# A change to a kernel

A Trainium2 kernel in raw Bass. Each change is traced through the code before it is run; then its result is given, and at the end why.

## The inputs

From the reference program:

~~~python
kernel_name = 'mk_metaformer_d2_conv_nchw128_r4_ab1854'
~~~

The reference program's inputs, by name, type and shape:

~~~text
x: float32 [2, 32, 64, 64]
L0_conv_e0b0c1: float32 [32, 32, 3, 3]
L0_conv_e0b0c2: float32 [32, 32, 3, 3]
L0_conv_e0b1c1: float32 [32, 32, 3, 3]
L0_conv_e0b1c2: float32 [32, 32, 3, 3]
L0_conv_e1b0c1: float32 [32, 32, 3, 3]
L0_conv_e1b0c2: float32 [32, 32, 3, 3]
L0_conv_e1b0ds: float32 [32, 32, 1, 1]
L0_conv_e1b1c1: float32 [32, 32, 3, 3]
L0_conv_e1b1c2: float32 [32, 32, 3, 3]
L0_conv_e2b0c1: float32 [32, 32, 3, 3]
L0_conv_e2b0c2: float32 [32, 32, 3, 3]
L0_conv_e2b0ds: float32 [32, 32, 1, 1]
L0_conv_e2b1c1: float32 [32, 32, 3, 3]
L0_conv_e2b1c2: float32 [32, 32, 3, 3]
L0_conv_dec0w: float32 [32, 32, 2, 2]
L0_conv_dec1w: float32 [32, 32, 2, 2]
L0_ffn_gate_w: float32 [16, 32]
L0_ffn_gate_b: float32 [16]
L0_ffn_weight1: float32 [16, 33, 128]
L0_ffn_weight2: float32 [16, 129, 32]
L1_conv_Wv: float32 [32, 32]
L1_conv_bv: float32 [32]
L1_conv_Wom: float32 [32, 108]
L1_conv_bom: float32 [108]
L1_conv_Wo: float32 [32, 32]
L1_conv_gamma: float32 [32]
L1_conv_beta: float32 [32]
L1_conv_Wc: float32 [32, 32]
L1_ffn_gate_w: float32 [16, 32]
L1_ffn_gate_b: float32 [16]
L1_ffn_weight1: float32 [16, 33, 128]
L1_ffn_weight2: float32 [16, 129, 32]
~~~

## The kernel

This version passes the check below. Parts that the changes do not touch are left out, as marked.

~~~python
# ... lines 1 to 3 stand in the diff
from concourse import mybir
F32 = mybir.dt.float32
I32 = mybir.dt.int32
ALU = mybir.AluOpType
ACT = mybir.ActivationFunctionType
AX_X = mybir.AxisListType.X
NI, C, HW = 2, 32, 64
R = 4
NY = HW // R
COLS = NI * NY * HW
BANK = 512
NQ = COLS // BANK
EXP, TOPK, HID = 16, 8, 128
TOK = 1024
LOW = -3.0e38
# ... lines 19 to 31 stand in the diff
S2 = ["e1b0c1", "e2b0c1"]
DS = ["e1b0ds", "e2b0ds"]
DEC = ["dec0w", "dec1w"]
RAW3 = (len(S1) + len(S2)) * 288
RAWN = RAW3 + 2 * 32 + 2 * 128
def columns(*sizes):
    at, out = 0, {}
    for name, n in sizes:
        out[name] = (at, at + n)
        at += n
    return out, at
CONST, NCONST = columns(
# ... lines 44 to 49 stand in the diff
    def put(name, a):
        lo, hi = CONST[name]
        t[:a.shape[0], lo:hi] = a
    p = np.arange(128)
    put("ident", np.eye(128))
    put("chan_mean", (p[:, None] // 32 == p[None] // 32) / 32.0)
# ... lines 56 to 66 left out
    put("half", np.tile(np.eye(2).reshape(1, 4), (128, 1)))
    put("eps6", np.full((128, 1), 1e-6))
    put("eps5", np.full((128, 1), 1e-5))
    j = np.arange(108) % 27
    k = j % 9
    put("tapoff", np.where(j < 9, k % 3 - 1, np.where(j < 18, k // 3 - 1, 0))[:, None])
    ys = YS0 + np.arange(2 * NYP)
# ... lines 74 to 79 stand in the diff
    put("xhigh", np.tile(xs[::XC] - 1, (128, 1)))
    return t
def metaformer_kernel(nc, x, convw, gate_w, gate_b, w1, w2, w2b, wv, bv, wom, bom, wo, gamma, beta,
                      wct, consts, out, taps=None):
    with ExitStack() as ctx:
        def sb(name, shape, dt=F32):
            return ctx.enter_context(nc.sbuf_tensor(name, shape, dt))
        def sem(name):
            return ctx.enter_context(nc.semaphore(name))
        planes = nc.dram_tensor("planes", [NI * G * PLANE], F32, kind="Internal").ap()
        om_dram = nc.dram_tensor("om_dram", [108, NI, NY, R * HW], F32, kind="Internal").ap()
        smp_dram = nc.dram_tensor("smp_dram", [NI * G * NY, R * CG * HW], F32, kind="Internal").ap()
        short_dram = nc.dram_tensor("short_dram", [128, COLS], F32, kind="Internal").ap()
        X = sb("X", [128, COLS])
        cst = sb("cst", [128, NCONST])
        Wv_bd = sb("Wv_bd", [128, 128])
# ... lines 96 to 106 stand in the diff
        def const(name, parts=128):
# ... lines 108 to 113 stand in the diff
        Ew = area(9152, 512)
        Dw = area(30736, 1024)
        A = [area(10176 + i * 2376, 2376).rearrange("p (n y x) -> p n y x", n=NI, y=NY + 2) for i in range(3)]
        B = [area(26000 + i * 680, 680).rearrange("p (n y x) -> p n y x", n=NI, y=10) for i in range(3)]
        D = [area(28040 + i * 216, 216).rearrange("p (n y x) -> p n y x", n=NI, y=6) for i in range(3)]
# ... lines 119 to 121 left out
        U = area(23296, COLS)
# ... lines 123 to 143 left out
        dxy = area(0, 3 * TAPS)
        dx, dy, mk = (area(i * TAPS, TAPS) for i in range(3))
        hx = area(6912, XC * TAPS).rearrange("p (j t) -> p j t", j=XC)
        ay = area(29952, 2 * TAPS).rearrange("p (h t) -> p h t", h=2)
# ... lines 148 to 153 stand in the diff
        psW = ctx.enter_context(nc.psum_tensor("psW", [128, 2, BANK], F32))
        T0 = ctx.enter_context(nc.psum_tensor("T0", [128, BANK], F32))
        T1 = ctx.enter_context(nc.psum_tensor("T1", [128, BANK], F32))
        x_in, cst_in, raw_in, small_in = sem("x_in"), sem("cst_in"), sem("raw_in"), sem("small_in")
        ffn_in = sem("ffn_in")
        zeroed, planes_zero = sem("zeroed"), sem("planes_zero")
        borders = sem("borders")
        w_zero, w_ready, t_ready = sem("w_zero"), sem("w_ready"), sem("t_ready")
        bd_ready = sem("bd_ready")
# ... lines 163 to 168 left out
        f_top, f_ex, f_cand, f_ct, f_pack = sem("f_top"), sem("f_ex"), sem("f_cand"), sem("f_ct"), sem("f_pack")
        f_back, f_msk, f_max, f_rest = sem("f_back"), sem("f_msk"), sem("f_max"), sem("f_rest")
        f_exp, f_exp2, f_den, f_rden, f_dif, f_p = (sem("f_exp"), sem("f_exp2"), sem("f_den"), sem("f_rden"),
                                                    sem("f_dif"), sem("f_p"))
        f_pt, f_pts, f_pool, f_pooled = sem("f_pt"), sem("f_pts"), sem("f_pool"), sem("f_pooled")
        f_h, f_gelu, f_o, f_ob, f_ot, f_obs, f_y = (sem("f_h"), sem("f_gelu"), sem("f_o"), sem("f_ob"),
                                                    sem("f_ot"), sem("f_obs"), sem("f_y"))
        f_one = sem("f_one")
        d_val, d_vals, d_vst, d_om, d_oma, d_omv, d_omst, d_dxy = (
# ... lines 178 to 188 stand in the diff
            sem("d_mean"), sem("d_dev"), sem("d_varm"))
        d_std, d_sc, d_bn, d_zs, d_wc = sem("d_std"), sem("d_sc"), sem("d_bn"), sem("d_zs"), sem("d_wc")
        stored = sem("stored")
        def bank(t, q):
            return t[:, q * BANK:(q + 1) * BANK]
        def inner(t, n, y0, ny, step=1, dx=0, w=None, r0=0, r1=128):
# ... lines 195 to 197 left out
        CONVS = [("e0b0c1", A[0], A[1], None, None, 64), ("e0b0c2", A[1], A[2], A[0], None, 64),
# ... lines 199 to 203 left out
        CHUNKS = []
# ... lines 205 to 212 left out
        def chunk_out(eng, j):
            _, _, who, n = CHUNKS[j]
# ... lines 215 to 222 left out
        def psum_view(j, size):
            n, y0, ny = chunk_view(size, CHUNKS[j][1])
# ... lines 225 to 235 left out
        def dcn_load_tiles(sp, l):
# ... lines 237 to 239 left out
            for n in range(NI):
                for g in range(G):
                    at = (n * G + g) * PLANE - YS0 * CG * PCOLS - X0
                    dst = bass.AP(planes.tensor, at, [[PCOLS, 32], [R * CG * PCOLS, NY], [1, HW]])
# ... lines 244 to 257 left out
        def load_ffn(sp, f):
            if f == 1:
                sp.wait_ge(d_smp, 2 * NQ)
            sp.dma_start(W1s, w1[f].rearrange("e d h -> d e h")).then_inc(ffn_in, 16)
            sp.dma_start(W2s, w2[f, :, 0:HID].rearrange("e h o -> h e o")).then_inc(ffn_in, 16)
            sp.dma_start(W2b, w2b[f]).then_inc(ffn_in, 16)
            sp.dma_start(gb, bass.AP(gate_b.tensor, f * EXP, [[0, 8], [1, EXP], [1, 1]])).then_inc(ffn_in, 16)
# ... lines 265 to 289 stand in the diff
            return regs
        @block.sync
        def _(sp):
            sp.dma_start(cst[:, :], consts).then_inc(cst_in, 16)
            for n in range(NI):
                for r in range(R):
                    src = bass.AP(x.tensor, n * C * HW * HW + r * HW, [[HW * HW, C], [R * HW, NY], [1, HW]])
                    sp.dma_start(X[32 * r:32 * r + 32, n * 1024:(n + 1) * 1024].rearrange(
                        "p (y x) -> p y x", x=HW), src).then_inc(x_in, 16)
# ... lines 299 to 308 left out
            sp.dma_start(vecs[:, 1:2], bass.AP(gamma.tensor, 0, [[0, R], [1, C], [1, 1]])).then_inc(small_in, 16)
            sp.dma_start(vecs[:, 2:3], bass.AP(beta.tensor, 0, [[0, R], [1, C], [1, 1]])).then_inc(small_in, 16)
            sp.dma_start(vecs[0:108, 3:4], bass.AP(bom.tensor, 0, [[1, 108], [1, 1]])).then_inc(small_in, 16)
            load_ffn(sp, 0)
            pairs, chunks = counters(sp)
            for l in range(2):
                if l == 0:
# ... lines 316 to 321 stand in the diff
                def load_bands(cx, iy, nch, done):
                    for h in range(2):
                        sp.wait_ge(v_free[h], done + 1)
                        for ng in range(NI * G):
                            src = bass.AP(planes.tensor, (iy * 2 + h) * (CG * PCOLS) + cx * XC + ng * PLANE,
                                          [[R * CG * PCOLS, NY], [PCOLS, R * CG], [1, WB]])
                            sp.dma_start(Vt[16 * ng:16 * ng + 16, h], src).then_inc(v_loaded[h], 16)
# ... lines 329 to 340 left out
            for q in range(NQ):
                sp.wait_ge(x_upd, 3 * NQ + q + 1)
                n, half = divmod(q, 2)
                for r in range(R):
                    dst = bass.AP(out.tensor, n * C * HW * HW + half * 8 * R * HW + r * HW,
# ... lines 346 to 350 left out
        def _(pool):
# ... lines 352 to 378 left out
            pool.wait_ge(w_ready, made[0])
            pool.memset(zeros, 0.0).then_inc(zeroed, 1)
            pool.wait_ge(zeroed, 1)
# ... lines 382 to 391 stand in the diff
            act.wait_ge(w_zero, 1)
            act.wait_ge(raw_in, 16 * R)
            for r in range(R):
                lo, hi = max(r - 1, 0), min(r + 2, R)
                src = raw3[32 * r:32 * r + 32, 0:len(S1), :, lo - r + 1:hi - r + 1, :]
                act.activation(T3[32 * r:32 * r + 32, :, :, 32 * lo:32 * hi].rearrange("p v k m -> p (v k) m"),
# ... lines 398 to 432 left out
        def unet_pe(pe):
# ... lines 434 to 436 left out
            for j, (i, q, _, _) in enumerate(CHUNKS):
                name, src, _, _, ds_src, size = CONVS[i]
# ... lines 439 to 444 left out
                n, y0, ny = chunk_view(size, q)
                ps = psum_view(j, size)
                if name in S1:
                    v, first = S1.index(name), True
                    for k in range(3):
                        pe.matmul(ps, T3[:, v, k, :], inner(src, n, y0 + 1, ny, 1, k), start=first, stop=False,
                                  skip_group_check=True)
                        first = False
                    for k in range(3):
                        pe.matmul(ps[0:32], raw3[96:128, v, k, 2, :], inner(src, n, y0, ny, 1, k, r0=96),
                                  start=False, stop=False, skip_group_check=True, tile_position=(96, 0))
                        mm = pe.matmul(ps[96:128], raw3[0:32, v, k, 0, :],
                                       inner(src, n, y0 + 2, ny, 1, k, r1=32), start=False, stop=True,
                                       skip_group_check=True, tile_position=(0, 96))
                    if ds_src is not None:
                        pe.wait_ge(w_ready, W_ALL)
                        u = 0 if size == 32 else 1
                        for b in range(2):
                            mm = pe.matmul(ps, E3[:, u, b, :], inner(ds_src, n, 1 + b, ny, 2, 1, size),
                                           start=False, stop=True, skip_group_check=True)
                else:
# ... lines 466 to 471 left out
                    for k in range(3):
                        mm = pe.matmul(ps[0:32], raw3[96:128, len(S1) + v, k, 2, :],
                                       inner(src, n, 0, ny, 2, k, size, r0=96), start=False, stop=True,
                                       skip_group_check=True, tile_position=(96, 0))
                mm.then_inc(conv_sum, 1)
            chunk_out(pe, len(CHUNKS) - 1)
            for h in range(2):
                for l in range(2):
                    o = bank(psA, 0).rearrange("p (n y a x b) -> p n y a x b", n=NI, y=4, a=2, b=2)[:, :, :, h, :, l]
                    for n in range(NI):
                        mm = pe.matmul(o[:, n], D3[:, 0, h, l, :], inner(D[2], n, 1, 4, 1, 1)[:, 0],
# ... lines 483 to 485 left out
            for q in range(NQ):
                n, half = divmod(q, 2)
                for h in range(2):
                    for l in range(2):
                        o = bank(psA, q).rearrange("p (y a x b) -> p y a x b", y=4, a=2, b=2)[:, :, h, :, l]
                        mm = pe.matmul(o, D3[:, 1, h, l, :], inner(B[0], n, 1 + 4 * half, 4, 1, 1)[:, 0],
                                       start=True, stop=True, skip_group_check=True)
                mm.then_inc(up_sum, 1)
        def unet_act(act):
            for j, (i, q, who, _) in enumerate(CHUNKS):
                if who != "act":
                    continue
                _, _, dst, _, _, size = CONVS[i]
# ... lines 499 to 564 left out
        OB = FX[:, 396:460].rearrange("p (h o) -> p h o", h=2)
        def ffn_pe(pe, f):
# ... lines 567 to 615 left out
            for e in range(EXP):
                mm = pe.matmul(T1[0:32, 2 * e:2 * e + 2], W2s[:, e, :], hid[:, 2 * e:2 * e + 2], start=True,
# ... lines 618 to 622 left out
            for q in range(NQ):
                for h in range(2):
                    for r in range(R):
                        o = psA[32 * r:32 * r + 32, q * BANK + h * 256:q * BANK + h * 256 + 256]
                        mm = pe.matmul(o.rearrange("p (b t) -> p b t", b=2), OB[32 * q:32 * q + 32, h, :],
# ... lines 628 to 648 left out
        def ffn_dve(dve, f):
# ... lines 650 to 714 left out
            for n in range(NI):
                ins = dve.tensor_tensor(
                    o[:, n], T1[0:32, 0:32].rearrange("p (e n) -> p n e", n=NI)[:, n:n + 1].broadcast_to([32, 4, EXP]),
                    W2b.rearrange("p (q e) -> p q e", q=1).broadcast_to([32, 4, EXP]), ALU.add)
            ins.then_inc(f_ob, 1)
            dve.wait_ge(f_ot, f + 1)
            for h in range(2):
                ins = dve.tensor_scalar(OB[:, h, :], T0[:, 0:32], const("parity")[:, h:h + 1], None, ALU.mult)
            ins.then_inc(f_obs, 1)
# ... lines 724 to 730 stand in the diff
                    pe.wait_ge(ln_out, 2 * NQ + q + 1)
                else:
                    pe.wait_ge(d_bn, q + 1)
                if q == 0:
                    pe.wait_ge(bd_ready, 4)
                pe.matmul(bank(psA, q), Wv_bd[:, :], bank(src, q), start=True, stop=True).then_inc(d_val, 1)
            for r in range(R):
                for q in range(NQ):
# ... lines 739 to 741 left out
                    pe.matmul([psW[:, 0], psW[:, 1], T0, T1][k % 4][0:108, :], Wom_r[32 * r:32 * r + 32, :],
                              bank(src, q)[32 * r:32 * r + 32, :], start=True, stop=True,
                              tile_position=(32 * r, 0)).then_inc(d_om, 1)
            pe.wait_ge(z_bank, l + 1)
# ... lines 746 to 771 stand in the diff
                    pe.wait_ge(d_smp, NQ * (l + 1))
                pe.matmul(bank(psA, q), Wo_bd[:, :], bank(VAL, q), start=True, stop=True).then_inc(d_wo, 1)
            pe.wait_ge(d_agg, l + 1)
            pe.matmul(T0[:, 0:1], const("row_mean"), small[:, 8:9], start=True, stop=True).then_inc(d_mean, 1)
            pe.wait_ge(d_dev, 3 * l + 3)
            pe.matmul(T1[:, 0:1], const("row_mean"), small[:, 10:11], start=True, stop=True).then_inc(d_varm, 1)
# ... lines 778 to 781 left out
        def dcn_act(act, l, pairs, chunks, abses):
# ... lines 783 to 798 left out
            act.wait_ge(d_rng, l + 1)
            def hat(dst, src, shift, done):
                act.activation(dst, src, ACT.Abs, bias=shift).then_inc(hat_abs, 1)
# ... lines 802 to 816 stand in the diff
            act.wait_ge(d_sc, 4 * l + 4)
            for q in range(NQ):
                if l == 0:
                    act.activation(bank(T2, q), bank(psA, q), ACT.Relu, bias=small[:, 14:15],
                                   scale=small[:, 13:14]).then_inc(d_bn, 1)
# ... lines 822 to 828 stand in the diff
                dve.tensor_tensor(Wv_bd[:, :].rearrange("p (g r c) -> p g r c", g=G, r=R),
                                  raw1[:, 0, :].rearrange("p (g r c) -> p g r c", g=G, r=1).broadcast_to(
                                      [128, G, R, CG]),
                                  rs.rearrange("p (g r c) -> p g r c", g=1, c=1).broadcast_to([128, G, R, CG]),
                                  ALU.mult).then_inc(bd_ready, 1)
# ... lines 834 to 841 left out
            for k in range(1, R * NQ, 2):
                r, q = divmod(k, NQ)
                dve.wait_ge(d_om, 16 * l + k + 1)
                dve.tensor_scalar(OMs[:, q // 2, q % 2 * 8:q % 2 * 8 + 8, r, :],
                                  [psW[:, 0], psW[:, 1], T0, T1][k % 4][0:108, :].rearrange(
# ... lines 847 to 919 stand in the diff
                dve.wait_ge(d_wo, NQ * l + q + 1)
                dve.bn_stats(stats[:, q, :], bank(psA, q)).then_inc(d_st, 1)
            dve.wait_ge(d_st, NQ * (l + 1))
            dve.bn_aggr(small[:, 8:10], stats[:, :, :]).then_inc(d_agg, 1)
            dve.wait_ge(d_mean, l + 1)
            dve.tensor_tensor(small[:, 12:13], small[:, 8:9], T0[:, 0:1], ALU.subtract).then_inc(d_dev, 1)
            dve.wait_ge(d_dev, 3 * l + 1)
            dve.tensor_tensor(small[:, 12:13], small[:, 12:13], small[:, 12:13], ALU.mult).then_inc(d_dev, 1)
# ... lines 928 to 938 left out
            if l == 1:
                dve.wait_ge(d_shld, 16)
                for q in range(NQ):
                    dve.wait_ge(d_bn, NQ + q + 1)
                    dve.tensor_tensor(bank(Zt, q), bank(Zt, q), bank(SHT, q), ALU.add).then_inc(d_zs, 1)
                for q in range(NQ):
                    dve.wait_ge(d_wc, q + 1)
                    dve.tensor_tensor(bank(X, q), bank(X, q), bank(psA, q), ALU.add).then_inc(x_upd, 1)
        LN_FOR = [(0, x_loaded, "eps6"), (1, x_updated(0), "eps5"), (2, x_updated(1), "eps6"),
                  (3, x_updated(2), "eps5")]
# ... lines 949 to 962 stand in the diff
        def _(act):
            act.wait_ge(cst_in, 16)
            pairs, chunks = counters(act)
            abses = act.alloc_register("abses_run")
            act.reg_mov(abses, 0)
# ... lines 968 to 973 left out
            for l in range(2):
                dcn_act(act, l, pairs, chunks, abses)
            ln_act(act, 3, "eps5")
            ffn_act(act, 1)
# ... lines 978 to 984 stand in the diff
                dve.memset(t[:, :, 1:ny - 1, 0:w:w - 1], 0.0).then_inc(borders, 1)
            ln_dve(dve, 0, X, x_loaded,
                   lambda q: inner(A[0], q // 2, 1 + q % 2 * 8, 8, 1, 1)[:, 0])
            unet_dve(dve)
            ln_dve(dve, 1, X, x_updated(0), lambda q: bank(U, q))
# ... lines 990 to 996 stand in the diff
    def a(name):
        return np.asarray(inputs[name])
    w3 = np.stack([a("L0_conv_" + n) for n in S1 + S2])
    w3 = w3.transpose(2, 0, 4, 3, 1)[:, :, :, ::-1, :].reshape(C, RAW3)
    ds = np.stack([a("L0_conv_" + n)[:, :, 0, 0] for n in DS]).transpose(2, 0, 1).reshape(C, 64)
# ... lines 1002 to 1004 left out
    def planes(t):
        off = t[:, :, 0:18].reshape(-1, G, K, 2).transpose(0, 1, 3, 2).reshape(-1, G, 18)
# ... lines 1007 to 1037 left out
~~~

## The check

Each version is built for the chip and then run in the instruction-level simulator with its race detector on. The run must end, and the outputs must be finite and agree with the reference within bounds. A version can fail by a data race, a semaphore race, a deadlock, NaN or inf, wrong values, a read of memory that it has not written, or a refusal by the build. The simulator fills memory that was never written with NaN and refuses most reads of bytes that still belong to an earlier tile. The race detector takes semaphore waits and drains, with what follows from them, as order. Queue order serves between TensorE's matmuls and transposes, except in the row-tile case below; on another engine it does not order a compute instruction's write after an earlier compute instruction's read, whatever the distance. It also counts as data races, when nothing orders them, two engines on one PSUM bank and 32-partition quadrant, reads included; two matmuls from different row tiles of one tiling mode into one bank and quadrant; and two Pool instructions in which different Q7 cores both read or both write the same 16 partitions, the cores being counted from each operand's start partition. A wait on an engine's compute instruction covers its earlier compute instructions. Most reads of SBUF or PSUM bytes last written under another tensor's name are refused, padding included.

## Change 1, to the kernel above

~~~diff
--- before.py
+++ after.py
@@ -1,3 +1,4 @@
+import itertools
 from contextlib import ExitStack
 import numpy as np
 import concourse.bass as bass
@@ -19,13 +20,16 @@
 G, K, CG = 4, 9, 8
 TAPS = K * R * HW
 XC, NXC, X0 = 10, 13, -65
-NYP, YS0 = 66, -66
+NYP, YS0 = 64, -64
+XP = XC // 2
+TRI = 3 * R * HW
 PROWS = 2 * NYP + HW
 PCOLS = XC * NXC + HW
 WB = HW + XC - 1
 PLANE = PROWS * CG * PCOLS
-STEPS = 2 * XC
-FOLD = 3
+TAPS_FULL = (9, 1, 4)
+TAPS_TWO = (6, 2, 2)
+LEAD = 2
 ZERO = NI * G * PLANE // (128 * 4)
 BN_S = float(1.0 / np.sqrt(1.0 + 0.001))
 S1 = ["e0b0c1", "e0b0c2", "e0b1c1", "e0b1c2", "e1b0c2", "e1b1c1", "e1b1c2", "e2b0c2", "e2b1c1", "e2b1c2"]
@@ -44,6 +48,8 @@
     ("ident", 128), ("chan_mean", 128), ("row_mean", 128), ("same_expert", 128), ("to_expert", 32),
     ("from_expert", 128), ("quarter", 4), ("parity", 2), ("rowsel", 4), ("colsel", 4), ("half", 4),
     ("eps6", 1), ("eps5", 1), ("tapoff", 1), ("ytab", 2 * NYP), ("xtab", XC * NXC),
+    ("yabove", 2 * NYP), ("ybelow", 2 * NYP), ("xabove", XP * NXC), ("xbelow", XP * NXC), ("taprow", 3),
+    ("fromend", XP * NXC), ("fromstart", XP * NXC),
     ("ylow", NYP), ("yhigh", NYP), ("xlow", NXC), ("xhigh", NXC))
 def constants():
     t = np.zeros((128, NCONST), np.float32)
@@ -74,6 +80,14 @@
     xs = X0 + np.arange(XC * NXC)
     put("ytab", np.tile(-ys, (128, 1)))
     put("xtab", np.tile(-xs, (128, 1)))
+    sp, xp = np.concatenate([ys[0::2], ys[1::2]]), xs[::2]
+    put("yabove", np.tile(-sp - 1, (9, 1)))
+    put("ybelow", np.tile(sp - 1, (9, 1)))
+    put("xabove", np.tile(-xp - 2, (9, 1)))
+    put("xbelow", np.tile(xp - 1, (9, 1)))
+    put("taprow", np.arange(9)[:, None] // 3 == np.arange(3)[None])
+    put("fromend", np.tile(XP - np.arange(XP * NXC) % XP, (128, 1)))
+    put("fromstart", np.tile(np.arange(XP * NXC) % XP + 1, (128, 1)))
     put("ylow", np.tile(-(ys[::2] + 2), (128, 1)))
     put("yhigh", np.tile(ys[::2] - 1, (128, 1)))
     put("xlow", np.tile(-(xs[::XC] + XC), (128, 1)))
@@ -96,11 +110,12 @@
         Wo_bd = sb("Wo_bd", [128, 128])
         Wc_bd = sb("Wc_bd", [128, 128])
         Wom_r = sb("Wom_r", [128, 108])
-        raw1 = sb("raw1", [128, 3, 32])
         vecs = sb("vecs", [128, 4])
         stats = sb("stats", [128, 4, 6])
         small = sb("small", [128, 16])
         ranges = sb("ranges", [1, 4], I32)
+        words = sb("words", [1, NYP * NXC], I32)
+        packed_i_sb = sb("packed_i", [NYP, NXC], I32)
         arena = sb("arena", [128, 47936])
         def area(at, n):
             return arena[:, at:at + n]
@@ -108,6 +123,7 @@
             lo, hi = CONST[name]
             return cst[0:parts, lo:hi]
         ident = const("ident")
+        raw1 = area(43360, 96).rearrange("p (w c) -> p w c", w=3)
         raw = area(0, RAWN)
         Tw = area(3776, 3840)
         Sw = area(7616, 1536)
@@ -148,6 +164,21 @@
         Pt = area(34560, 2 * TAPS).rearrange("p (h t) -> p h t", h=2)
         Mt = area(39168, 2 * 2048).rearrange("p (h t) -> p h t", h=2)
         Vt = area(43264, 2 * 32 * WB).rearrange("p (h s w) -> p h s w", h=2, w=WB)
+        hxs = area(6912, XC * TAPS)
+        ext = area(34560, 36)
+        ext_img = area(34600, 32)[0:9, :]
+        ext_g = area(34632, 16)[0:9, :].rearrange("p (i g) -> p i g", i=4)
+        cmp_y = [area(34650 + i * 512, 512)[0:9, :].rearrange("p (g s) -> p g s", g=G) for i in range(2)]
+        cmp_x = [area(35674 + i * 272, 272)[0:9, :].rearrange("p (g s) -> p g s", g=G) for i in range(2)]
+        NACT = XP * NXC + 3
+        reach = area(36220, 2 * NACT)[0:NYP, :].rearrange("p (h s) -> p h s", h=2)
+        scaled = area(36360, 2 * XP * NXC)[0:NYP, :].rearrange("p (h s) -> p h s", h=2)
+        first, last, word = (area(36500 + 2 * NXC * i, 2 * NXC)[0:NYP, :].rearrange("p (h s) -> p h s", h=2)
+                             for i in range(3))
+        kinds = area(36580, 4)[0:NYP, :].rearrange("p (i h) -> p i h", i=2)
+        packed = area(36586, NXC)[0:NYP, :]
+        rng_cmp = area(36740, 2 * (NXC + NYP))[0:1, :]
+        packed_i = packed_i_sb[:, :]
         zeros = area(36744, ZERO)
         zero_bank = area(43264, BANK)
         psA = ctx.enter_context(nc.psum_tensor("psA", [128, COLS], F32))
@@ -178,11 +209,15 @@
             sem("d_val"), sem("d_vals"), sem("d_vst"), sem("d_om"), sem("d_oma"), sem("d_omv"), sem("d_omst"),
             sem("d_dxy"))
         d_short, d_ext, d_all, d_rng, d_cmp = sem("d_short"), sem("d_ext"), sem("d_all"), sem("d_rng"), sem("d_cmp")
-        hat_abs, hx_ready, hx_free, ay_ready, ay_free, ay_masked = (
-            sem("hat_abs"), sem("hx_ready"), sem("hx_free"), sem("ay_ready"), sem("ay_free"), sem("ay_masked"))
+        d_kext, d_tr, d_reach, d_act, d_words, words_in = (sem("d_kext"), sem("d_tr"), sem("d_reach"), sem("d_act"),
+                                                           sem("d_words"), sem("words_in"))
+        hat_abs, hx_ready, hx_free, ay_ready, ay_free = (
+            sem("hat_abs"), sem("hx_ready"), sem("hx_free"), sem("ay_ready"), sem("ay_free"))
+        ay_outer, ay_middle = sem("ay_outer"), sem("ay_middle")
         v_loaded, v_free = [sem("v_loaded0"), sem("v_loaded1")], [sem("v_free0"), sem("v_free1")]
-        p_mult, p_ready, w_sum, m_ready, acc_sum = (sem("p_mult"), sem("p_ready"), sem("w_sum"), sem("m_ready"),
-                                                    sem("acc_sum"))
+        p_mult, p_part, p_ready, w_sum, m_ready, acc_sum = (
+            sem("p_mult"), sem("p_part"), sem("p_ready"), sem("w_sum"), sem("m_ready"), sem("acc_sum"))
+        v_zero = sem("v_zero")
         z_bank, acc_zero = sem("z_bank"), sem("acc_zero")
         d_smp, d_smst, d_smld, d_shld, d_wo, d_st, d_agg, d_mean, d_dev, d_varm = (
             sem("d_smp"), sem("d_smst"), sem("d_smld"), sem("d_shld"), sem("d_wo"), sem("d_st"), sem("d_agg"),
@@ -265,25 +300,52 @@
             for r in range(R):
                 sp.dma_start(graw[32 * r:32 * r + 32, :], gate_w[f]).then_inc(ffn_in, 16)
         FFN_IN = 16 * (4 + R)
-        def walk(eng, pairs, chunks, body, chunk_start=None, chunk_end=None):
+        def walk(eng, pairs, chunks, body, first=None, chunk_end=None):
             xlo = eng.value_load(ranges[0:1, 0:1], min_val=0, max_val=NXC - 1)
             xhi = eng.value_load(ranges[0:1, 1:2], min_val=1, max_val=NXC)
             ylo = eng.value_load(ranges[0:1, 2:3], min_val=0, max_val=NYP - 1)
             yhi = eng.value_load(ranges[0:1, 3:4], min_val=1, max_val=NYP)
             with eng.Fori(xlo, xhi) as cx:
                 nch = eng.snap(chunks)
-                if chunk_start is not None:
-                    chunk_start(cx, nch)
-                with eng.Fori(ylo, yhi) as iy:
-                    body(cx, iy, nch, eng.snap(pairs))
+                if first is not None:
+                    first(cx, ylo, nch, eng.snap(pairs))
                     eng.reg_add(pairs, pairs, 1)
+                def others(start):
+                    with eng.Fori(start, yhi) as iy:
+                        body(cx, iy, nch, eng.snap(pairs))
+                        eng.reg_add(pairs, pairs, 1)
+                if first is None:
+                    others(ylo)
+                else:
+                    with eng.If(ylo + 1 < yhi):
+                        others(ylo + 1)
+                        eng.nop()
                 if chunk_end is not None:
                     chunk_end()
                 eng.reg_add(chunks, chunks, 1)
             return eng.snap(pairs)
-        def counters(eng):
+        def load_word(eng, word_reg, cx, iy):
+            eng.reg_load(word_reg, words[0:1, bass.ds(iy * NXC + cx, 1)])
+            return eng.snap(word_reg)
+        def hold(eng, value, lo, hi):
+            reg = eng.alloc_register(f"held{next(held)}")
+            eng.reg_mov(reg, value)
+            return eng.snap(reg, min_val=lo, max_val=hi)
+        held = itertools.count()
+        def row_fields(eng, w, h):
+            b = 8 * h
+            return (hold(eng, (w >> b) & 7, 0, XP - 1), hold(eng, (w >> (b + 3)) & 7, 1, XP),
+                    hold(eng, (w >> (b + 6)) & 1, 0, 1), hold(eng, ((w >> (b + 7)) & 1) * TRI, 0, TRI))
+        def by_kind(eng, full, run):
+            with eng.If(full > 0):
+                run(TAPS_FULL)
+                eng.nop()
+            with eng.If(full < 1):
+                run(TAPS_TWO)
+                eng.nop()
+        def counters(eng, names=("pairs_run", "chunks_run")):
             regs = []
-            for name in ("pairs_run", "chunks_run"):
+            for name in names:
                 reg = eng.alloc_register(name)
                 eng.reg_mov(reg, 0)
                 regs.append(reg)
@@ -316,6 +378,8 @@
                     sp.wait_ge(ln_out, 3 * NQ)
                     sp.dma_start(short_dram, U).then_inc(d_short, 16)
                 dcn_load_tiles(sp, l)
+                sp.wait_ge(d_words, l + 1)
+                sp.dma_start(words[:, :], packed_i).then_inc(words_in, 16)
                 sp.wait_ge(d_vst, 128 * (l + 1))
                 sp.wait_ge(d_rng, l + 1)
                 sp.wait_ge(acc_zero, NQ * (l + 1))
@@ -382,10 +446,38 @@
             pool.dma_start(planes.rearrange("(p a w) -> p a w", p=128, a=4),
                            zeros.rearrange("p (a w) -> p a w", a=1).broadcast_to([128, 4, ZERO]))\
                 .then_inc(planes_zero, 16)
+            pairs, chunks, shifts, word_reg = counters(pool, ("pairs_run", "chunks_run", "shifts_run", "word"))
             for l in range(2):
-                pool.wait_ge(d_ext, 4 * (l + 1))
+                pool.wait_ge(d_ext, l + 1)
                 pool.partition_all_reduce(small[:, 4:8], small[:, 0:4], 128, bass.bass_isa.ReduceOp.max)\
                     .then_inc(d_all, 1)
+                pool.wait_ge(d_all, l + 1)
+                pool.wait_ge(d_rng, l + 1)
+                pool.wait_ge(words_in, 16 * (l + 1))
+                pool.sem_inc(p_ready, LEAD)
+                if l > 0:
+                    pool.reg_add(shifts, shifts, LEAD)
+                def folds(cx, iy, nch, done):
+                    w = load_word(pool, word_reg, cx, iy)
+                    for h in range(2):
+                        lo, hi, full, off = row_fields(pool, w, h)
+                        pool.wait_ge(ay_ready, done * 2 + (h + 1))
+                        pool.wait_ge(p_ready, pool.snap(shifts) + LEAD)
+                        pool.tensor_tensor(ay[:, h, TRI:2 * TRI], ay[:, h, TRI:2 * TRI], mk[:, TRI:2 * TRI],
+                                           ALU.mult).then_inc(ay_middle, 1)
+                        def run(kind):
+                            _, _, fold = kind
+                            with pool.Fori(lo, hi):
+                                n = pool.snap(shifts)
+                                pool.wait_ge(ay_middle, done * 2 + (h + 1))
+                                for i in range(2):
+                                    pool.wait_ge(p_part, n + (LEAD + i + 1))
+                                    pool.wait_ge(p_ready, n + (LEAD + i))
+                                    a, b = (Pt[:, i, o * 256:(o + fold) * 256] for o in (0, fold))
+                                    pool.tensor_tensor(a, a, b, ALU.add).then_inc(p_ready, 1)
+                                pool.reg_add(shifts, shifts, 2)
+                        by_kind(pool, full, run)
+                walk(pool, pairs, chunks, folds)
             pool.wait_ge(planes_zero, 16)
         W_ALL = 22 + 4 + 2 * R
         def banded_act(act):
@@ -724,7 +816,7 @@
             for q in range(NQ):
                 dve.wait_ge(f_y, NQ * f + q + 1)
                 dve.tensor_tensor(bank(X, q), bank(X, q), bank(psA, q), ALU.add).then_inc(x_upd, 1)
-        def dcn_pe(pe, l, pairs, chunks):
+        def dcn_pe(pe, l, pairs, chunks, shifts, word_reg):
             src = U if l == 0 else T2
             for q in range(NQ):
                 if l == 0:
@@ -746,26 +838,54 @@
             pe.wait_ge(d_vals, NQ * (l + 1))
             pe.wait_ge(d_oma, 8 * (l + 1))
             pe.wait_ge(d_omv, 8 * (l + 1))
+            pe.wait_ge(d_kext, l + 1)
+            for i in range(4):
+                mm = pe.transpose(T0[0:9, i * 128:(i + 1) * 128], ext[:, i * 9:(i + 1) * 9], ident)
+            mm.then_inc(d_tr, 1)
+            pe.wait_ge(d_reach, 2 * (l + 1))
+            for h in range(2):
+                for g in range(G):
+                    mm = pe.matmul(T1[0:NYP, h * NACT:(h + 1) * NACT], cmp_y[0][:, g, h * NYP:(h + 1) * NYP],
+                                   cmp_x[0][:, g, :], start=g == 0, stop=g == G - 1, skip_group_check=True)
+            mm.then_inc(d_act, 1)
+            pe.matmul(psW[:, 0, 0:256], ident, zero_bank[:, 0:256], start=True, stop=True, skip_group_check=True)\
+                .then_inc(w_sum, 1)
+            pe.matmul(psW[:, 1, 0:256], ident, zero_bank[:, 0:256], start=True, stop=True, skip_group_check=True)\
+                .then_inc(w_sum, 1)
             for q in range(NQ):
                 pe.matmul(bank(psA, q), ident, zero_bank, start=True, stop=True, skip_group_check=True)\
                     .then_inc(acc_zero, 1)
+            pe.wait_ge(acc_zero, NQ * (l + 1))
+            pe.sem_inc(acc_sum, 1)
+            if l > 0:
+                pe.reg_add(shifts, shifts, LEAD)
             pe.wait_ge(d_rng, l + 1)
+            pe.wait_ge(words_in, 16 * (l + 1))
+            def add_values(n, i):
+                pe.wait_ge(m_ready, n + (LEAD + i + 1))
+                for q in range(NQ):
+                    mm = pe.matmul(bank(psA, q), ident, bank(Mt[:, i % 2], q), start=False, stop=True,
+                                   skip_group_check=True)
+                mm.then_inc(acc_sum, 1)
             def sums(cx, iy, nch, done):
-                for s in range(STEPS + 1):
-                    if s < STEPS:
-                        pe.wait_ge(p_ready, done * STEPS + (s + 1))
-                        for k in range(FOLD, K):
-                            mm = pe.matmul(psW[:, s % 2, 0:256], ident, Pt[:, s % 2, k * 256:(k + 1) * 256],
-                                           start=k == FOLD, stop=k == K - 1, skip_group_check=True)
-                        mm.then_inc(w_sum, 1)
-                    if s > 0:
-                        t = s - 1
-                        pe.wait_ge(m_ready, done * STEPS + (t + 1))
-                        for q in range(NQ):
-                            mm = pe.matmul(bank(psA, q), ident, bank(Mt[:, t % 2], q), start=False, stop=True,
-                                           skip_group_check=True)
-                        mm.then_inc(acc_sum, 1)
+                w = load_word(pe, word_reg, cx, iy)
+                for h in range(2):
+                    lo, hi, full, off = row_fields(pe, w, h)
+                    def run(kind):
+                        _, _, left = kind
+                        with pe.Fori(lo, hi):
+                            n = pe.snap(shifts)
+                            for i in range(2):
+                                pe.wait_ge(p_ready, n + (LEAD + i + 1))
+                                for k in range(left):
+                                    mm = pe.matmul(psW[:, i, 0:256], ident, Pt[:, i, k * 256:(k + 1) * 256],
+                                                   start=k == 0, stop=k == left - 1, skip_group_check=True)
+                                mm.then_inc(w_sum, 1)
+                                add_values(n, i - 1)
+                            pe.reg_add(shifts, shifts, 2)
+                    by_kind(pe, full, run)
             walk(pe, pairs, chunks, sums)
+            add_values(pe.snap(shifts), -1)
             for q in range(NQ):
                 if q == 0:
                     pe.wait_ge(d_smld, 128 * (l + 1))
@@ -802,15 +922,19 @@
                 act.reg_add(abses, abses, 1)
                 act.wait_ge(hat_abs, act.snap(abses))
                 act.activation(dst, dst, ACT.Relu, bias=1.0, scale=-1.0).then_inc(done, 1)
-            def column_hats(cx, nch):
+            def row_hat(iy, h, done):
+                act.wait_ge(ay_free, done * 2 + (h + 1))
+                hat(ay[:, h, :], dy, const("ytab")[:, bass.ds(iy * 2 + h, 1)], ay_ready)
+            def first_hats(cx, iy, nch, done):
+                row_hat(iy, 0, done)
                 act.wait_ge(hx_free, nch + 1)
                 for j in range(XC):
                     hat(hx[:, j, :], dx, const("xtab")[:, bass.ds(cx * XC + j, 1)], hx_ready)
+                row_hat(iy, 1, done)
             def row_hats(cx, iy, nch, done):
                 for h in range(2):
-                    act.wait_ge(ay_free, done * 2 + (h + 1))
-                    hat(ay[:, h, :], dy, const("ytab")[:, bass.ds(iy * 2 + h, 1)], ay_ready)
-            walk(act, pairs, chunks, row_hats, column_hats)
+                    row_hat(iy, h, done)
+            walk(act, pairs, chunks, row_hats, first=first_hats)
             act.wait_ge(d_varm, l + 1)
             act.wait_ge(d_dev, 3 * l + 3)
             act.activation(small[:, 11:12], T1[:, 0:1], ACT.Sqrt, bias=const("eps5")).then_inc(d_std, 1)
@@ -822,7 +946,8 @@
                 else:
                     act.activation(bank(Zt, q), bank(psA, q), ACT.Identity, bias=small[:, 14:15],
                                    scale=small[:, 13:14]).then_inc(d_bn, 1)
-        def dcn_dve(dve, l, pairs, chunks):
+        OWN_STEPS = 37
+        def dcn_dve(dve, l, pairs, chunks, shifts, column, word_reg):
             if l == 0:
                 dve.wait_ge(small_in, 16 * (4 * R + G + 3))
                 rs, cs = const("rowsel"), const("colsel")
@@ -847,73 +972,165 @@
                                       "p (y x) -> p y x", x=HW),
                                   vecs[0:108, 3:4], None, ALU.add).then_inc(d_omv, 1)
             dve.memset(zero_bank, 0.0).then_inc(z_bank, 1)
+            own = [0]
+            def step(ins):
+                ins.then_inc(d_cmp, 1)
+                own[0] += 1
+            def settle():
+                dve.wait_ge(d_cmp, OWN_STEPS * l + own[0])
             dve.wait_ge(d_dxy, 128 * (l + 1))
             for i, (t, op) in enumerate(((dx, ALU.min), (dx, ALU.max), (dy, ALU.min), (dy, ALU.max))):
-                dve.tensor_reduce(small[:, i:i + 1], t, AX_X, op).then_inc(d_cmp, 1)
-            dve.wait_ge(d_cmp, 16 * l + 4)
+                step(dve.tensor_reduce(ext[:, i * 9:(i + 1) * 9], t.rearrange("p (k t) -> p k t", k=K), AX_X, op))
+            settle()
+            lows = ext.rearrange("p (a b k) -> p a b k", a=2, b=2)[:, :, 0, :]
+            dve.tensor_scalar(lows, lows, -1.0, None, ALU.mult).then_inc(d_kext, 1)
+            dve.wait_ge(d_kext, l + 1)
+            dve.tensor_reduce(small[:, 0:4], ext.rearrange("p (i k) -> p i k", i=4), AX_X, ALU.max)\
+                .then_inc(d_ext, 1)
+            dve.wait_ge(d_tr, l + 1)
+            step(dve.tensor_reduce(ext_img, T0[0:9, :].rearrange("p (i y) -> p i y", y=NY), AX_X, ALU.max))
+            settle()
+            e4 = ext_img.rearrange("p (i n g) -> p i n g", i=4, n=NI)
+            step(dve.tensor_tensor(ext_g, e4[:, :, 0, :], e4[:, :, 1, :], ALU.max))
+            settle()
+            ny, nx = 2 * NYP, XP * NXC
+            for out_, names, kind, w in ((cmp_y, ("yabove", "ybelow"), 2, ny), (cmp_x, ("xabove", "xbelow"), 0, nx)):
+                for i in range(2):
+                    step(dve.tensor_tensor(out_[i][:, :, 0:w],
+                                           const(names[i], 9).rearrange("p (g s) -> p g s", g=1).broadcast_to([9, G, w]),
+                                           ext_g[:, kind + i, :].rearrange("p (g s) -> p g s", s=1).broadcast_to(
+                                               [9, G, w]), ALU.is_lt))
+            step(dve.tensor_copy(cmp_x[0][:, :, nx:nx + 3],
+                                 const("taprow", 9).rearrange("p (g s) -> p g s", g=1).broadcast_to([9, G, 3])))
+            settle()
+            dve.tensor_tensor(cmp_y[0], cmp_y[0], cmp_y[1], ALU.mult).then_inc(d_reach, 1)
+            dve.tensor_tensor(cmp_x[0][:, :, 0:nx], cmp_x[0][:, :, 0:nx], cmp_x[1][:, :, 0:nx], ALU.mult)\
+                .then_inc(d_reach, 1)
+            dve.wait_ge(d_all, l + 1)
+            names = (("xlow", ALU.is_ge), ("xhigh", ALU.is_lt), ("ylow", ALU.is_ge), ("yhigh", ALU.is_lt))
+            at = [0, NXC, 2 * NXC, 2 * NXC + NYP]
+            rt = area(36700, 40)[0:1, :]
+            for i, (name, op) in enumerate(names):
+                tab = const(name, 1)
+                step(dve.tensor_scalar(rng_cmp[:, at[i]:at[i] + tab.shape[1]], tab, small[0:1, 4 + i:5 + i], None, op))
+            settle()
+            for i, (name, op) in enumerate(names):
+                step(dve.tensor_reduce(rt[:, i:i + 1], rng_cmp[:, at[i]:at[i] + const(name, 1).shape[1]], AX_X,
+                                       ALU.add))
+            settle()
             for i in range(4):
-                dve.tensor_scalar(small[:, i:i + 1], small[:, i:i + 1], -1.0 if i % 2 == 0 else 1.0, None,
-                                  ALU.mult).then_inc(d_ext, 1)
-            dve.wait_ge(d_all, l + 1)
-            fr = area(47936 - 80, 80)[0:1, :]
-            for i, (name, op) in enumerate((("xlow", ALU.is_ge), ("xhigh", ALU.is_lt), ("ylow", ALU.is_ge),
-                                            ("yhigh", ALU.is_lt))):
-                tab = const(name, 1)
-                w = tab.shape[1]
-                dve.tensor_scalar(fr[:, 0:w], tab, small[0:1, 4 + i:5 + i], None, op).then_inc(d_cmp, 1)
-                dve.wait_ge(d_cmp, 16 * l + 5 + 3 * i)
-                dve.tensor_reduce(fr[:, 70 + i:71 + i], fr[:, 0:w], AX_X, ALU.add).then_inc(d_cmp, 1)
-                dve.wait_ge(d_cmp, 16 * l + 6 + 3 * i)
                 n = NXC if i < 2 else NYP
                 lo, hi = (0.0, n - 1.0) if i % 2 == 0 else (1.0, float(n))
-                dve.tensor_scalar(fr[:, 74 + i:75 + i], fr[:, 70 + i:71 + i], lo, hi, ALU.max, ALU.min)\
-                    .then_inc(d_cmp, 1)
-                dve.wait_ge(d_cmp, 16 * l + 7 + 3 * i)
-            dve.tensor_copy(ranges[:, :], fr[:, 74:78]).then_inc(d_rng, 1)
-            dve.wait_ge(d_rng, l + 1)
+                step(dve.tensor_scalar(rt[:, 4 + i:5 + i], rt[:, i:i + 1], lo, hi, ALU.max, ALU.min))
+            settle()
+            dve.tensor_copy(ranges[:, :], rt[:, 4:8]).then_inc(d_rng, 1)
+            dve.wait_ge(d_act, l + 1)
+            step(dve.tensor_scalar(reach, T1[0:NYP, 0:2 * NACT].rearrange("p (h s) -> p h s", h=2), 0.0, None,
+                                   ALU.is_gt))
+            settle()
+            for name, dst in (("fromend", first), ("fromstart", last)):
+                step(dve.tensor_tensor(scaled, reach[:, :, 0:nx],
+                                       const(name, NYP).rearrange("p (h s) -> p h s", h=1).broadcast_to([NYP, 2, nx]),
+                                       ALU.mult))
+                settle()
+                step(dve.tensor_reduce(dst, scaled.rearrange("p h (c j) -> p h c j", j=XP), AX_X, ALU.max))
+                settle()
+            b0, b2 = reach[:, :, nx:nx + 1], reach[:, :, nx + 2:nx + 3]
+            k0, k1 = kinds[:, 0, :].rearrange("p (h o) -> p h o", o=1), kinds[:, 1, :].rearrange("p (h o) -> p h o", o=1)
+            step(dve.tensor_scalar(last, last, 1.0, None, ALU.max))
+            step(dve.tensor_scalar(first, first, -1.0, float(XP), ALU.mult, ALU.add))
+            step(dve.tensor_tensor(k0, b0, b2, ALU.mult))
+            step(dve.tensor_scalar(k1, b0, -128.0, 128.0, ALU.mult, ALU.add))
+            settle()
+            step(dve.scalar_tensor_tensor(out=first, in0=last, scalar=-1.0, in1=first, op0=ALU.add, op1=ALU.min))
+            step(dve.scalar_tensor_tensor(out=k1, in0=k0, scalar=64.0, in1=k1, op0=ALU.mult, op1=ALU.add))
+            settle()
+            step(dve.scalar_tensor_tensor(out=word, in0=last, scalar=8.0, in1=first, op0=ALU.mult, op1=ALU.add))
+            settle()
+            step(dve.tensor_tensor(word, word, k1.broadcast_to([NYP, 2, NXC]), ALU.add))
+            settle()
+            step(dve.scalar_tensor_tensor(out=packed, in0=word[:, 1, :], scalar=256.0, in1=word[:, 0, :],
+                                          op0=ALU.mult, op1=ALU.add))
+            settle()
+            dve.tensor_copy(packed_i, packed).then_inc(d_words, 1)
+            assert own[0] == OWN_STEPS, own[0]
+            dve.memset(Vt[:, 1], 0.0).then_inc(v_zero, 1)
             if l == 0:
                 dve.sem_inc(v_free[0], 1)
-                dve.sem_inc(v_free[1], 1)
                 dve.sem_inc(hx_free, 1)
-                dve.sem_inc(ay_free, 2)
-                dve.sem_inc(acc_sum, 2)
+                dve.sem_inc(ay_free, 1)
+            dve.sem_inc(p_mult, LEAD)
+            dve.sem_inc(p_part, LEAD)
+            dve.sem_inc(m_ready, 1)
+            if l > 0:
+                dve.reg_add(shifts, shifts, LEAD)
+            dve.reg_mov(column, 0)
+            dve.wait_ge(v_zero, l + 1)
+            dve.wait_ge(d_rng, l + 1)
+            dve.wait_ge(d_words, l + 1)
+            dve.wait_ge(words_in, 16 * (l + 1))
+            def product(h, c, n, i, nch, off, kind):
+                taps, fold, _ = kind
+                w = taps * R * HW
+                dve.wait_ge(hx_ready, nch * XC + c + 1)
+                dve.wait_ge(w_sum, n + (LEAD + i - 1))
+                dve.tensor_tensor(Pt[:, i, 0:w], ay[:, h, bass.ds(off, w)] if taps < K else ay[:, h, :],
+                                  hxs[:, bass.ds(c * TAPS + off if taps < K else c * TAPS, w)],
+                                  ALU.mult).then_inc(p_mult, 1)
+                dve.wait_ge(p_mult, n + (LEAD + i + 1))
+                a, b = (Pt[:, i, o * 256:(o + fold) * 256] for o in (taps - 2 * fold, taps - fold))
+                dve.tensor_tensor(a, a, b, ALU.add).then_inc(p_part, 1)
+            def weigh(h, c, n, i):
+                dve.wait_ge(w_sum, n + (LEAD + i + 1))
+                dve.wait_ge(acc_sum, n + (LEAD + i - 1))
+                w = psW[:, i % 2, 0:256].rearrange("p (r o x) -> p r o x", r=R, o=1)
+                dve.tensor_tensor(Mt[:, i % 2].rearrange("p (r c x) -> p r c x", r=R, c=CG),
+                                  Vt[:, h, :, bass.ds(c, HW)].rearrange("p (r c) x -> p r c x", r=R),
+                                  w.broadcast_to([128, R, CG, HW]), ALU.mult).then_inc(m_ready, 1)
             def weights(cx, iy, nch, done):
-                def product(s):
-                    h, j = divmod(s, XC)
-                    if j == 0:
+                word_now = load_word(dve, word_reg, cx, iy)
+                for h in range(2):
+                    lo, hi, full, off = row_fields(dve, word_now, h)
+                    def run(kind):
                         dve.wait_ge(ay_ready, done * 2 + (h + 1))
-                        dve.tensor_tensor(ay[:, h, :], ay[:, h, :], mk, ALU.mult).then_inc(ay_masked, 1)
-                        dve.wait_ge(ay_masked, done * 2 + (h + 1))
-                    if h == 0:
-                        dve.wait_ge(hx_ready, nch * XC + (j + 1))
-                    if s >= 2:
-                        dve.wait_ge(w_sum, done * STEPS + (s - 1))
-                    dve.tensor_tensor(Pt[:, s % 2], ay[:, h, :], hx[:, j, :], ALU.mult).then_inc(p_mult, 1)
-                    dve.wait_ge(p_mult, done * STEPS + (s + 1))
-                    a, b = Pt[:, s % 2, 0:FOLD * 256], Pt[:, s % 2, FOLD * 256:2 * FOLD * 256]
-                    dve.tensor_tensor(b, a, b, ALU.add).then_inc(p_ready, 1)
-                def weigh(s):
-                    h, j = divmod(s, XC)
-                    dve.wait_ge(w_sum, done * STEPS + (s + 1))
-                    if j == 0:
+                        if kind[0] == K:
+                            a, m = (t.rearrange("p (a t) -> p a t", a=3)[:, 0:3:2, :] for t in (ay[:, h, :], mk))
+                        else:
+                            a, m = ay[:, h, bass.ds(off * 2, TRI)], mk[:, bass.ds(off * 2, TRI)]
+                        dve.tensor_tensor(a, a, m, ALU.mult).then_inc(ay_outer, 1)
+                        n = dve.snap(shifts)
+                        c = hold(dve, lo * 2, 0, XC - 2)
+                        dve.wait_ge(ay_outer, done * 2 + (h + 1))
+                        dve.wait_ge(ay_middle, done * 2 + (h + 1))
+                        product(h, c, n, 0, nch, off, kind)
+                        dve.sem_inc(ay_free, 1)
+                        weigh(1 - h, dve.snap(column, min_val=0, max_val=XC - 1), n, -1)
+                        product(h, c + 1, n, 1, nch, off, kind)
+                        dve.wait_ge(m_ready, n + LEAD)
+                        dve.sem_inc(v_free[1 - h], 1)
                         dve.wait_ge(v_loaded[h], done * 128 + 128)
-                    dve.wait_ge(acc_sum, done * STEPS + (s + 1))
-                    w = psW[:, s % 2, 0:256].rearrange("p (r o x) -> p r o x", r=R, o=1)
-                    dve.tensor_tensor(Mt[:, s % 2].rearrange("p (r c x) -> p r c x", r=R, c=CG),
-                                      Vt[:, h, :, j:j + HW].rearrange("p (r c) x -> p r c x", r=R),
-                                      w.broadcast_to([128, R, CG, HW]), ALU.mult).then_inc(m_ready, 1)
-                    if j == XC - 1:
-                        dve.wait_ge(m_ready, done * STEPS + (s + 1))
-                        dve.sem_inc(v_free[h], 1)
-                        dve.sem_inc(ay_free, 1)
-                for s in range(STEPS + 1):
-                    if s < STEPS:
-                        product(s)
-                    if s > 0:
-                        weigh(s - 1)
-            done = walk(dve, pairs, chunks, weights, chunk_end=lambda: dve.sem_inc(hx_free, 1))
-            dve.wait_ge(acc_sum, done * STEPS + 2)
-            dve.wait_ge(p_ready, done * STEPS)
+                        weigh(h, c, n, 0)
+                        dve.reg_add(shifts, shifts, 2)
+                        with dve.If(lo + 1 < hi):
+                            with dve.Fori(lo + 1, hi) as jp:
+                                n = dve.snap(shifts)
+                                c = hold(dve, jp * 2, 2, XC - 2)
+                                product(h, c, n, 0, nch, off, kind)
+                                weigh(h, hold(dve, jp * 2 - 1, 1, XC - 3), n, -1)
+                                product(h, c + 1, n, 1, nch, off, kind)
+                                weigh(h, c, n, 0)
+                                dve.reg_add(shifts, shifts, 2)
+                            dve.nop()
+                    by_kind(dve, full, run)
+                    dve.reg_mov(column, hi * 2 - 1)
+            def chunk_done():
+                dve.wait_ge(p_mult, dve.snap(shifts) + LEAD)
+                dve.sem_inc(hx_free, 1)
+            walk(dve, pairs, chunks, weights, chunk_end=chunk_done)
+            n = dve.snap(shifts)
+            weigh(1, dve.snap(column, min_val=0, max_val=XC - 1), n, -1)
+            dve.wait_ge(acc_sum, n + LEAD)
+            dve.wait_ge(p_part, n + LEAD)
             for q in range(NQ):
                 dve.tensor_copy(bank(SMP, q), bank(psA, q)).then_inc(d_smp, 1)
             for q in range(NQ):
@@ -949,14 +1166,14 @@
         @block.tensor
         def _(pe):
             pe.wait_ge(cst_in, 16)
-            pairs, chunks = counters(pe)
+            pairs, chunks, shifts, word_reg = counters(pe, ("pairs_run", "chunks_run", "shifts_run", "word"))
             ln_pe(pe, 0, X, x_loaded)
             unet_pe(pe)
             ln_pe(pe, 1, X, x_updated(0))
             ffn_pe(pe, 0)
             ln_pe(pe, 2, X, x_updated(1))
             for l in range(2):
-                dcn_pe(pe, l, pairs, chunks)
+                dcn_pe(pe, l, pairs, chunks, shifts, word_reg)
             ln_pe(pe, 3, X, x_updated(2))
             ffn_pe(pe, 1)
         @block.scalar
@@ -978,7 +1195,8 @@
         @block.vector
         def _(dve):
             dve.wait_ge(cst_in, 16)
-            pairs, chunks = counters(dve)
+            pairs, chunks, shifts, column, word_reg = counters(
+                dve, ("pairs_run", "chunks_run", "shifts_run", "last_column", "word"))
             for t in A + B + D:
                 ny, w = t.shape[2], t.shape[3]
                 dve.memset(t[:, :, 0:ny:ny - 1, :], 0.0).then_inc(borders, 1)
@@ -990,7 +1208,7 @@
             ffn_dve(dve, 0)
             ln_dve(dve, 2, X, x_updated(1), lambda q: bank(U, q))
             for l in range(2):
-                dcn_dve(dve, l, pairs, chunks)
+                dcn_dve(dve, l, pairs, chunks, shifts, column, word_reg)
             ln_dve(dve, 3, X, x_updated(2), lambda q: bank(U, q))
             ffn_dve(dve, 1)
 def prepare(inputs):
~~~

### Trace

1. The diff, in order.
 - Constants: `NYP` 66→64, `YS0` -66→-64, new `XP`=5, `TRI`=768, `TAPS_FULL = (9, 1, 4)`, `TAPS_TWO = (6, 2, 2)`, `LEAD`=2; `STEPS` and `FOLD` go.
 - New tables `yabove` to `fromstart`.
 - `raw1` moves into the arena at 43360; `words` and `packed_i` are new SBUF tensors; scratch views run from 34560 to 36894.
 - New semaphores `d_kext`, `d_tr`, `d_reach`, `d_act`, `d_words`, `words_in`, `ay_outer`, `ay_middle`, `p_part`, `v_zero`.
 - `walk` gets a peeled first row; `load_word`, `hold`, `row_fields`, `by_kind` are added.
 - SP loads `words`. Pool multiplies the middle of `ay` and folds `Pt`.
 - PE transposes into `T0`, counts reach in `T1`, zeroes psW, then sums `left` taps per step and adds values one step late.
 - ACT interleaves row and column hats. DVE builds the packed words and runs the new pipeline.

2. Planes with the smaller `NYP`. `PROWS` = 192, `PCOLS` = 194, `PLANE` = 297984, so `ZERO` = 4656 and `zeros` spans 36744 to 41400. The last band row read is 127 + 60 + 3 = 190 and the last column 120 + 72 = 192, both inside. A shift of +64 reads only padding, so dropping it loses nothing.

3. Scratch space. `cmp_y` ends at 35674, `cmp_x` at 36218, `reach` at 36356, `scaled` at 36490, `word` at 36578, `kinds` at 36584, `packed` at 36599, and `rt` spans 36700 to 36740. None overlap. `rng_cmp` spans 36740 to 36894 and crosses `zeros`. Can it be written while the plane-zeroing DMA still reads? DVE has waited `d_dxy`, whose loads SP issues around the value stores into `planes`. The wait on `planes_zero` would stand among the left-out lines 237 to 257, so this cannot be settled from what is printed.

4. `raw1` at 43360 lies inside `zero_bank` (43264 to 43776). Does the memset overwrite it too early? PE waits `bd_ready` 4 before its first value matmul and its offset matmuls follow. DVE waits `d_om` before `memset(zero_bank)`, so the weight building counted by those four increments is past. Who else uses these columns between load and use is left out.

5. `OWN_STEPS`. Extremes 4, image 1, groups 1, comparisons 4, taprow 1 give 11. Ranges 4+4+4 give 23. Reach gives 24, the two-name loop 28, the next four 32, two more 34, then 35, 36, 37. The assertion holds. In-place reads are each behind `settle()` or a named wait.

6. PSUM for the scan. `T0[0:9]` takes four 128-column transposes, 512 fp32 columns, one bank. `T1[0:64]` takes 136 columns. PE has waited `d_oma` and `d_omv`, so earlier readers are done, and DVE reads after `d_tr` and `d_act`. Two groups in `T1` are sequential with disjoint columns, so the second `start` clears only bits whose sums are finished.

7. Semaphore counts in the pipeline, layer 0, step m = n + i. `w_sum` has 2 from the zero matmuls, so step m brings it to m+3. `weigh` waits n+LEAD+i+1 = m+3, and `product` waits m+1, which is step m-2 finished with that `Pt` slot. `m_ready` begins at 1, the dummy m=-1 makes 2, and `add_values(0, -1)` waits 2. `acc_sum` begins at 1, add m makes m+3, and `weigh` waits m+1, which is add m-2, the same `Mt` slot. For N steps the end value is N+2; layer 1 has shifts N+2, one more increment gives N+3, and its dummy reaches N+4 = n+LEAD. Layer 1 is consistent.

8. psW slot reuse. Before PE writes step m, it has run `add_values` for m-2, which waits `m_ready` of m-2, so that read of the same bank is complete. The dummy reads psW 1 as zeros and `Vt[:, 1]` from the memset, behind `v_zero`. Its product is a finite zero.

9. Could `ay` or `Vt` deadlock? `ay_free` starts at 1; ACT's h=0 needs 1, h=1 needs 2. DVE gives the second after its first h=0 product, which needs `hx_ready`, issued between the two row hats. Next pair h=0 needs 3, given in h=1. `v_free[1]` is raised in h=0 of the same pair, after `m_ready` shows the previous half read. The cycle moves; `hx_free` rises after `p_mult` covers the chunk.

10. Word packing. Bits 0 to 2 hold `first`, 3 to 5 `last`, 6 `full`, 7 selects the upper triple. `k1` = 128 - 128·b0 + 64·b0·b2, so `full` is 1 exactly when tap rows 0 and 2 both reach the shift. Two halves make at most 65535, exact in fp32.

11. Does the fold cover every tap in the two-row kind? With `(6, 2, 2)` DVE adds `Pt` taps 4,5 into 2,3 (`taps - 2 * fold`, `taps - fold`). Pool adds taps 2,3 into 0,1. PE sums `range(left)` = taps 0,1. All six are counted once.

12. Same question for `TAPS_FULL = (9, 1, 4)`. The product fills taps 0 to 8. DVE has o = 7 and 8: tap 8 goes into 7. Pool has o = 0 and 1: tap 1 goes into 0. PE sums k = 0,1,2,3, which is (t0+t1)+t1+t2+t3. Tap 1 counts twice; 4, 5, 6, 7 and 8 never reach psW. No other instruction reads `Pt` taps 4 to 8 into a sum. The old code folded taps 0..2 into 3..5 and summed 3 to 8, covering all nine.

13. Is the full kind ever taken? Row 0 taps sit at -1 plus an offset, row 2 at +1 plus an offset. At shift 0, row 0 reaches when some offset exceeds 0 and row 2 when some offset is below 0. With 128 partitions of offsets of both signs, both hold for some tap and group, so shift 0 takes `TAPS_FULL`, where the middle taps mostly weigh. Both layers are hit. The numbers stay finite, since taps 0 to 3 are written every step.

14. Ordering of the fold. Pool waits `p_part`, PE waits `p_ready`, DVE's rewrite waits `w_sum`, so no race shows there. Pool's 2-input op and DVE's touch disjoint parts of `ay`, and DVE waits `ay_middle` before its product. Pool operands are all SBUF.

15. Weighing. The semaphore chain closes, and the open points (the `zeros` overlap, occupants of 43360, register use by `hold`) rest on unseen lines. The tap count in step 12 is wrong on every schedule whenever a full word occurs, as it must around shift 0. The forecast is finite output with lost taps, outside the bounds.

Verdict before the run: it gives wrong values (chance of passing: 5 in 100).

### Result

The version passed the check.

## Why change 1 passed

A near version was refused by the build:

~~~text
negative_wait: it waits on a semaphore against a negative constant, or a register that may be negative, for which a chip waits for ever: leave such a wait out: ['DVE_tmp_3897', 'DVE_tmp_3917', 'DVE_tmp_3984', 'DVE_tmp_4006', 'DVE_tmp_4085', 'DVE_tmp_4113', 'DVE_tmp_4182', 'DVE_tmp_4206', 'DVE_tmp_4311', 'DVE_tmp_4331', 'DVE_tmp_4398', 'DVE_tmp_4420', 'DVE_tm
[cut]
~~~

From that version to this one (the hunks that bear on the fault; 7 others are left out):

~~~diff
--- before.py
+++ after.py
@@ -30,4 +30,5 @@
 TAPS_FULL = (9, 1, 4)
 TAPS_TWO = (6, 2, 2)
+LEAD = 2
 ZERO = NI * G * PLANE // (128 * 4)
 BN_S = float(1.0 / np.sqrt(1.0 + 0.001))
@@ -1052,8 +1060,9 @@
                 dve.sem_inc(hx_free, 1)
                 dve.sem_inc(ay_free, 1)
-            dve.sem_inc(p_mult, 2)
-            dve.sem_inc(p_part, 2)
+            dve.sem_inc(p_mult, LEAD)
+            dve.sem_inc(p_part, LEAD)
             dve.sem_inc(m_ready, 1)
-            dve.reg_add(shifts, shifts, 2)
+            if l > 0:
+                dve.reg_add(shifts, shifts, LEAD)
             dve.reg_mov(column, 0)
             dve.wait_ge(v_zero, l + 1)
@@ -1065,14 +1074,14 @@
                 w = taps * R * HW
                 dve.wait_ge(hx_ready, nch * XC + c + 1)
-                dve.wait_ge(w_sum, n + (i - 1))
+                dve.wait_ge(w_sum, n + (LEAD + i - 1))
                 dve.tensor_tensor(Pt[:, i, 0:w], ay[:, h, bass.ds(off, w)] if taps < K else ay[:, h, :],
                                   hxs[:, bass.ds(c * TAPS + off if taps < K else c * TAPS, w)],
                                   ALU.mult).then_inc(p_mult, 1)
-                dve.wait_ge(p_mult, n + (i + 1))
+                dve.wait_ge(p_mult, n + (LEAD + i + 1))
                 a, b = (Pt[:, i, o * 256:(o + fold) * 256] for o in (taps - 2 * fold, taps - fold))
                 dve.tensor_tensor(a, a, b, ALU.add).then_inc(p_part, 1)
             def weigh(h, c, n, i):
-                dve.wait_ge(w_sum, n + (i + 1))
-                dve.wait_ge(acc_sum, n + (i - 1))
+                dve.wait_ge(w_sum, n + (LEAD + i + 1))
+                dve.wait_ge(acc_sum, n + (LEAD + i - 1))
                 w = psW[:, i % 2, 0:256].rearrange("p (r o x) -> p r o x", r=R, o=1)
                 dve.tensor_tensor(Mt[:, i % 2].rearrange("p (r c x) -> p r c x", r=R, c=CG),
~~~

The pass holds at two places.

The fold covers every tap because DVE unpacks `kind` differently from Pool and PE. DVE has `taps, fold, _ = kind`, Pool has `_, _, fold = kind` and PE has `_, _, left = kind`. With `TAPS_FULL = (9, 1, 4)`, DVE adds tap 8 into 7, Pool adds taps 4 to 7 into 0 to 3, and PE sums 0 to 3, so all nine count once. `(6, 2, 2)` works the same way.

The fragile place is the waits that look back in the pipeline. The near version had `dve.wait_ge(w_sum, n + (i - 1))` and `dve.wait_ge(acc_sum, n + (i - 1))`. With i = 0 each is n - 1, and the i = -1 call of `weigh` makes the second n - 2. Its `shifts` was raised by 2 beforehand, so the values met were likely not negative. The builder nevertheless refused registers that "may be negative", likely because the register's known lower bound did not include that increase. The printed part names only `DVE_tmp` registers.

Now `LEAD` sits in the constant: `n + (LEAD + i - 1)` is n + 0, n + 1 or n + 2 for i = -1, 0 or 1, and layer 0 starts `shifts` at 0. The `LEAD` increments of `p_mult` and `p_part`, and the two zero matmuls on `w_sum`, match that offset. The rule comes from the message.

On a chip. No chip run of this version is shown, and a pass in the simulator leaves that open.

The trace in hindsight. Step 12 went wrong. It states "Pool has o = 0 and 1: tap 1 goes into 0", taking Pool's fold as the middle entry of `TAPS_FULL`. Pool's line is `_, _, fold = kind`, so its fold is the third entry, 4. The slices `(0, fold)` then start at taps 0 and 4 and are 1024 columns wide. Reading that one unpacking would have shown full coverage.

Step 11 did not expose the slip because in `(6, 2, 2)` both entries equal 2. Step 13 argues that the full kind is taken, which does no harm without step 12, but its "Both layers are hit" has no fault to hit. Step 15 carries the error into the forecast.

Step 7's counts recount correctly, including m+1 for both look-back waits and N+4 for the dummy in layer 1. It did not ask whether an operand could be negative at n = 0, the point that the near version failed on; `LEAD + i - 1` at i = -1 gives 0.

To carry over. When several engines unpack one shared tuple, read each unpacking separately before tracing a case, and do not rely on a case whose entries are equal. When a pipeline waits on an earlier step through a register, check that the constant added keeps the expression from being negative at the register's lowest value.
